# Two mixture-of-experts layers with a spectral mixer and windowed attention

A Trainium2 kernel in Tile, and a series of changes to it. Each change is traced through the code, then its result is given.

The kernel handles 16 sequences of 512 tokens with features on the 128 partitions. In the first phase four `mixer_stream` generators, one for each half of the even and odd sequences, run four mixer layers per half, while a feed generator emits routing (`prep0`, `prep1`) and experts (`loop0`, `loop1`). A Python loop over turns interleaves the emission: every stream, once its first `p * LAG` turns are over, takes one step per turn, 41 steps per sequence, and `due` meters the feed steps. The feed hands `z`, `g0` and `last` to the streams through `given`, and the streams hand `x1[b]` back, announced by `written[b]`. Tile derives waits from the emitted code order and from the slots of each tag; the second phase then runs windowed softmax attention per sequence and multiplies in the expert gate `g1`.

## The inputs

The reference program's inputs, by name, type and shape:

~~~text
L0_attn_x: float32 [16, 512, 128]
L0_attn_ln1_w: float32 [4, 128]
L0_attn_ln1_b: float32 [4, 128]
L0_attn_attn_w: float32 [4, 128, 384]
L0_attn_attn_b: float32 [4, 384]
L0_attn_aproj_w: float32 [4, 128, 128]
L0_attn_aproj_b: float32 [4, 128]
L0_attn_ln2_w: float32 [4, 128]
L0_attn_ln2_b: float32 [4, 128]
L0_attn_fc_w: float32 [4, 128, 512]
L0_attn_fc_b: float32 [4, 512]
L0_attn_mproj_w: float32 [4, 512, 128]
L0_attn_mproj_b: float32 [4, 128]
L0_ffn_router_w: float32 [8, 128]
L0_ffn_w_gate: float32 [8, 128, 256]
L0_ffn_w_up: float32 [8, 128, 256]
L0_ffn_w_down: float32 [8, 256, 128]
L1_attn_W_qkv: float32 [128, 3072]
L1_attn_W_out: float32 [1024, 128]
L1_ffn_router_weight: float32 [32, 128]
L1_ffn_router_bias: float32 [32]
L1_ffn_gate_w: float32 [32, 64, 128]
L1_ffn_up_w: float32 [32, 64, 128]
L1_ffn_down_w: float32 [32, 128, 64]
L1_ffn_shared_gate_w: float32 [128, 128]
L1_ffn_shared_up_w: float32 [128, 128]
L1_ffn_shared_down_w: float32 [128, 128]
~~~

## The kernel

This version passes the check below.

~~~python
import math
from contextlib import ExitStack
import numpy as np
import concourse.bass as bass
import concourse.tile as tile
from concourse import mybir
from concourse._compat import with_exitstack
F32 = mybir.dt.float32
AF = mybir.ActivationFunctionType
ALU = mybir.AluOpType
AX = mybir.AxisListType
P = 128
NB = 16
S = 512
T = S // 2
NBLK = S // P
L = 4
NE0, HID0, K0 = 8, 256, 2
NE1, K1, NG, KG = 32, 4, 4, 2
NCH = 8
DH = 64
EPS = 1e-5
BIG = 1e30
MAGIC = 12582912.0
TWO_PI_BELOW = 6.283185
STEPS_M, STEPS_0, STEPS_1 = 41, 9, 18
LAG = 8
C_DHT, C_CEN, C_ID, C_TURN, C_TURN0, C_LAST, C_DESC, C_MEAN, C_MEAN0, C_G = (
    *range(0, 768, 128), 768, 800, 801, 802
)
C_END = C_G + S
V_AB, V_FB, V_LN1W, V_LN1B, V_PB, V_LN2W, V_LN2B, V_MB, V_END = 0, 3, 7, 8, 9, 10, 11, 12, 13
W_QKV, W_PROJ, W_FC, W_MP, W_END = 0, 3, 4, 8, 12
B_Q, B_K, B_O, B_END = 0, 1, 2, 3
SWAP = [(i + 16) % 32 for i in range(32)]
@with_exitstack
def recurrent_kernel(ctx: ExitStack, tc: tile.TileContext, a, out):
    nc = tc.nc
    const = ctx.enter_context(tc.tile_pool(name="const", bufs=1))
    dram = ctx.enter_context(tc.tile_pool(name="dram", bufs=1, space=bass.MemoryType.DRAM))
    wl = ctx.enter_context(tc.tile_pool(name="wl", bufs=L))
    wf = ctx.enter_context(tc.tile_pool(name="wf", bufs=1))
    small = ctx.enter_context(tc.tile_pool(name="small", bufs=4))
    cst = const.tile([P, C_END], F32, name="cst")
    nc.sync.dma_start(cst, a["cst"])
    rw0 = const.tile([P, NE0], F32, name="rw0")
    nc.sync.dma_start(rw0, a["rw0"])
    vec = const.tile([P, L, V_END], F32, name="vec")
    nc.sync.dma_start(vec, a["vec"])
    lw = []
    for l in range(L):
        t = wl.tile([P, W_END, P], F32, tag="lw", name=f"lw{l}")
        nc.sync.dma_start(t, a["lw"][l])
        lw.append(t)
    rw1 = const.tile([P, NE1], F32, name="rw1")
    nc.sync.dma_start(rw1, a["rw1"])
    rb1 = const.tile([P, NE1], F32, name="rb1")
    nc.sync.dma_start(rb1, a["rb1"])
    msk = const.tile([P, 2 * P], F32, name="msk")
    nc.sync.dma_start(msk, a["msk"])
    dht = cst[:, C_DHT : C_DHT + P]
    centre = cst[:, C_CEN : C_CEN + P]
    ident = cst[:, C_ID : C_ID + P]
    mean_col = cst[:, C_MEAN : C_MEAN + 1]
    basis = cst[:, C_TURN : C_TURN + P]
    basis0 = cst[:, C_TURN0 : C_TURN0 + P]
    mean_col0 = cst[:, C_MEAN0 : C_MEAN0 + 1]
    last_row = cst[:, C_LAST : C_LAST + P]
    filt = cst[:, C_G : C_G + S]
    def desc(n):
        return cst[:, C_DESC + 32 - n : C_DESC + 32]
    nhalf = const.tile([P, NBLK], F32, name="nhalf")
    nc.gpsimd.memset(nhalf, -0.5)
    x1, xn1, g1 = (
        [dram.tile([P, S], F32, name=f"{n}_{b}", tag=f"{n}_{b}") for b in range(NB)] for n in ("x1", "xn1", "g1")
    )
    gd0 = [dram.tile([NE0, S], F32, name=f"gd0_{b}", tag=f"gd0_{b}") for b in range(NB)]
    gd1 = [dram.tile([NE1, S], F32, name=f"gd1_{b}", tag=f"gd1_{b}") for b in range(NB)]
    turned = const.tile([P, L, 2], F32, name="turned")
    quarter = const.tile([P, 1], F32, name="quarter")
    nc.gpsimd.memset(quarter, 0.25)
    normed = [const.tile([P, T], F32, name=f"normed{p}") for p in range(4)]
    for t in normed:
        nc.gpsimd.memset(t, 1.0)
    def fold(l, pa, pc, pool):
        w, v = lw[l], vec[:, l, :]
        tr = pool.tile([P, 12, T], F32, tag=f"big{l}", name=f"wt{l}").rearrange("p a b -> p (a b)")
        pb = pa(f"pb{l}")
        for j in range(3):
            nc.tensor.matmul(
                pb[:, j : j + 1], lhsT=w[:, W_QKV + j, :], rhs=v[:, V_LN1B : V_LN1B + 1], start=True, stop=True
            )
        for j in range(4):
            nc.tensor.matmul(
                pb[:, 3 + j : 4 + j], lhsT=w[:, W_FC + j, :], rhs=v[:, V_LN2B : V_LN2B + 1], start=True, stop=True
            )
        for j, c in enumerate((V_PB, V_MB)):
            nc.tensor.matmul(pb[:, 8 + j : 9 + j], lhsT=basis, rhs=v[:, c : c + 1], start=True, stop=True)
        bias = small.tile([P, 7], F32, tag="bias", name=f"bias{l}")
        nc.vector.tensor_add(bias, pb[:, :7], v[:, V_AB : V_AB + 7])
        nc.vector.tensor_copy(turned[:, l, :], pb[:, 8:10])
        for first, at, n, c in ((W_QKV, 0, 3, V_LN1W), (W_FC, 3, 4, V_LN2W)):
            blk = w[:, first : first + n, :].rearrange("p j m -> p (j m)")
            nc.vector.tensor_scalar_mul(blk, blk, v[:, c : c + 1])
            diag = tr[:, at * P : (at + n) * P]
            for j in range(n):
                nc.vector.tensor_scalar_mul(diag[:, j * P : (j + 1) * P], ident, bias[:, at + j : at + j + 1])
            pw = pc(f"pw{l}{n}")
            nc.tensor.matmul(pw[:, : n * P], lhsT=basis0, rhs=blk, start=True, stop=False)
            nc.tensor.matmul(pw[:, : n * P], lhsT=last_row, rhs=diag, start=False, stop=True)
            nc.vector.tensor_copy(blk, pw[:, : n * P])
        pt = pa(f"pt{l}")
        nc.tensor.matmul(pt[:, :P], lhsT=w[:, W_PROJ, :], rhs=dht, start=True, stop=True)
        nc.scalar.copy(tr[:, 7 * P : 8 * P], pt[:, :P])
        pt = pc(f"pm{l}")
        for j in range(4):
            nc.tensor.transpose(pt[:, j * P : (j + 1) * P], w[:, W_MP + j, :], ident)
        nc.scalar.copy(tr[:, 8 * P : 12 * P], pt)
        for j0, n, first in ((7, 1, W_PROJ), (8, 4, W_MP)):
            pt = pa(f"pu{l}{n}")
            for j in range(n):
                nc.tensor.matmul(
                    pt[:, j * P : (j + 1) * P],
                    lhsT=tr[:, (j0 + j) * P : (j0 + j + 1) * P],
                    rhs=basis,
                    start=True,
                    stop=True,
                )
            nc.vector.tensor_copy(w[:, first : first + n, :].rearrange("p j m -> p (j m)"), pt[:, : n * P])
    def norm(src, dst, sq, bank, name, xs=None, p="e"):
        if xs is not None:
            xc = bank(f"xc_{name}")
            nc.tensor.matmul(xc, lhsT=centre, rhs=src, start=True, stop=True)
            nc.scalar.activation(sq, xc, AF.Square)
            nc.scalar.copy(xs, xc)
        else:
            nc.scalar.activation(sq, src, AF.Square)
        pv = bank(f"pv_{name}")
        n = src.shape[-1] // P
        for k in range(n):
            nc.tensor.matmul(
                pv[:, k : k + 1],
                lhsT=sq[:, k * P : (k + 1) * P],
                rhs=mean_col if xs is not None else mean_col0,
                start=True,
                stop=True,
            )
        yield
        ve = small.tile([P, NBLK], F32, tag=f"ve{p}", name=f"ve_{name}", bufs=2)
        nc.vector.tensor_scalar_add(ve[:, :n], pv[:, :n], EPS)
        rs = small.tile([P, NBLK], F32, tag=f"rs{p}", name=f"rs_{name}", bufs=2)
        nc.gpsimd.tensor_tensor(rs[:, :n], in0=ve[:, :n], in1=nhalf[:, :n], op=ALU.pow)
        bc = bank(f"bc_{name}")
        for k in range(n):
            nc.tensor.matmul(
                bc[:, k * P : (k + 1) * P],
                lhsT=rs[:, k : k + 1].to_broadcast([P, P]),
                rhs=ident,
                start=True,
                stop=True,
            )
        if xs is not None:
            nc.vector.tensor_mul(dst, bc[:, : n * P], xs)
        else:
            nc.vector.tensor_mul(dst[: P - 1], bc[: P - 1, : n * P], src[: P - 1])
        yield
    def first_max(dst, work, ng, n, name):
        m = small.tile([P, ng], F32, tag="tkm", name=f"m_{name}")
        nc.vector.tensor_reduce(m, work, axis=AX.X, op=ALU.max)
        c = small.tile([P, ng, n], F32, tag="tkc", name=f"c_{name}")
        nc.vector.tensor_tensor(c, work, m.unsqueeze(2).to_broadcast([P, ng, n]), op=ALU.is_equal)
        nc.vector.tensor_tensor(c, c, desc(n).unsqueeze(1).to_broadcast([P, ng, n]), op=ALU.mult)
        cm = small.tile([P, ng], F32, tag="tkn", name=f"cm_{name}")
        nc.vector.tensor_reduce(cm, c, axis=AX.X, op=ALU.max)
        nc.vector.tensor_tensor(dst, c, cm.unsqueeze(2).to_broadcast([P, ng, n]), op=ALU.is_equal)
        return m
    def drop(work, oh):
        nc.vector.scalar_tensor_tensor(work, in0=oh, scalar=-3.0e38, in1=work, op0=ALU.mult, op1=ALU.add)
    def top_k(mask, work, ng, n, k, name):
        first_max(mask, work, ng, n, f"{name}0")
        last = mask
        for i in range(1, k):
            drop(work, last)
            last = small.tile([P, ng, n], F32, tag="tko", name=f"oh_{name}{i}")
            first_max(last, work, ng, n, f"{name}{i}")
            nc.vector.tensor_add(mask, mask, last)
    def to_rows(gates, n, gd, pool, bank, name):
        pg = bank(f"pt_{name}")
        for k in range(NBLK):
            nc.tensor.transpose(pg[:n, k * P : (k + 1) * P], gates[:, k, :], ident)
        gt = pool.tile([n, S], F32, tag=f"gt{n}", name=f"gt_{name}", bufs=1)
        nc.scalar.copy(gt, pg[:n, :])
        nc.sync.dma_start(gd, gt)
    def prep0(b, pool, ps, given, kept):
        name = f"e{b}"
        x = pool.tile([P, S], F32, tag="x", name=f"x_{name}", bufs=2)
        nc.sync.dma_start(x, a["xT"][:, b * S : (b + 1) * S])
        xn = pool.tile([P, S], F32, tag="xn", name=f"xn_{name}", bufs=2)
        sq = pool.tile([P, S], F32, tag="h", name=f"sq_{name}", bufs=3)
        xs = pool.tile([P, S], F32, tag="h", name=f"xs_{name}", bufs=3)
        yield from norm(x, xn, sq, ps["b"], name, xs)
        pz = ps["b"](f"pz_{name}")
        nc.tensor.matmul(pz, lhsT=basis, rhs=xn, start=True, stop=True)
        z = pool.tile([P, S], F32, tag="z", name=f"z_{name}", bufs=4)
        nc.scalar.copy(z, pz)
        last = small.tile([P, L, 3], F32, tag="last", name=f"last_{name}", bufs=6)
        given[b] = [z, None, last]
        pl = ps["b"](f"pl_{name}")
        for k in range(NBLK):
            nc.tensor.matmul(
                pl[:, k * NE0 : (k + 1) * NE0], lhsT=xn[:, k * P : (k + 1) * P], rhs=rw0, start=True, stop=True
            )
        plv = pl[:, : NBLK * NE0].rearrange("p (k e) -> p k e", e=NE0)
        work = small.tile([P, NBLK, NE0], F32, tag="wk0", name=f"wk_{name}", bufs=1)
        nc.vector.tensor_copy(work, plv)
        sg = small.tile([P, NBLK, NE0], F32, tag="sg0", name=f"sg_{name}", bufs=1)
        nc.scalar.activation(sg, work, AF.Sigmoid)
        mask = small.tile([P, NBLK, NE0], F32, tag="mk0", name=f"mk_{name}", bufs=1)
        top_k(mask, work, NBLK, NE0, K0, f"{name}tk")
        yield
        nc.vector.tensor_mul(sg, sg, mask)
        den = small.tile([P, NBLK], F32, tag="den", name=f"den_{name}")
        nc.vector.tensor_reduce(den, sg, axis=AX.X, op=ALU.add)
        nc.vector.tensor_scalar_add(den, den, 1e-10)
        nc.vector.reciprocal(den, den)
        nc.vector.tensor_tensor(sg, sg, den.unsqueeze(2).to_broadcast([P, NBLK, NE0]), op=ALU.mult)
        to_rows(sg, NE0, gd0[b], pool, ps["b"], name)
        yield
        kept[0, b] = xn
    def loop0(b, pool, ps, given, kept):
        name, xn = f"e{b}", kept.pop((0, b))
        acc = ps["acc"](f"acc_{name}")
        for e in range(NE0):
            w = wf.tile([P, 6, P], F32, tag="ew0", name=f"w_{name}{e}", bufs=3)
            nc.sync.dma_start(w, a["ew0"][e])
            gb = wf.tile([P, S], F32, tag="gb", name=f"gb_{name}{e}", bufs=3)
            nc.sync.dma_start(gb, gd0[b][e : e + 1, :].to_broadcast([P, S]))
            xg = pool.tile([P, S], F32, tag="xg", name=f"xg_{name}{e}", bufs=2)
            nc.vector.tensor_mul(xg, gb, xn)
            for c in range(HID0 // P):
                pg = ps["g"](f"pg_{name}{e}{c}")
                nc.tensor.matmul(pg, lhsT=w[:, c, :], rhs=xn, start=True, stop=True)
                pu = ps["u"](f"pu_{name}{e}{c}")
                nc.tensor.matmul(pu, lhsT=w[:, 2 + c, :], rhs=xg, start=True, stop=True)
                h = pool.tile([P, S], F32, tag="h", name=f"h_{name}{e}{c}", bufs=3)
                nc.scalar.activation(h, pg, AF.Silu)
                nc.vector.tensor_mul(h, pu, h)
                nc.tensor.matmul(
                    acc,
                    lhsT=w[:, 4 + c, :],
                    rhs=h,
                    start=(e == 0 and c == 0),
                    stop=(e == NE0 - 1 and c == HID0 // P - 1),
                )
            yield
        g0 = pool.tile([P, S], F32, tag="g0", name=f"g0_{name}", bufs=4)
        nc.scalar.activation(g0, acc, AF.Silu)
        given[b][1] = g0
        yield
    def route1(b, xn, pool, bank, name):
        pl = bank(f"pl_{name}")
        for k in range(NBLK):
            nc.tensor.matmul(
                pl[:, k * NE1 : (k + 1) * NE1], lhsT=xn[:, k * P : (k + 1) * P], rhs=rw1, start=True, stop=True
            )
        shape = [P, NBLK, NE1]
        sc = small.tile(shape, F32, tag="sc1", name=f"sc_{name}", bufs=1)
        nc.scalar.activation(sc, pl[:, : NBLK * NE1].rearrange("p (k e) -> p k e", e=NE1), AF.Sigmoid)
        sfc = small.tile(shape, F32, tag="sf1", name=f"sfc_{name}", bufs=1)
        nc.vector.tensor_tensor(sfc, sc, rb1.unsqueeze(1).to_broadcast(shape), op=ALU.add)
        gv = sfc.rearrange("p k (g i) -> p (k g) i", g=NG)
        n8 = NE1 // NG
        oh = small.tile([P, NBLK * NG, n8], F32, tag="oh1", name=f"oh_{name}", bufs=1)
        m1 = first_max(oh, gv, NBLK * NG, n8, f"{name}ga")
        rest = small.tile([P, NBLK * NG, n8], F32, tag="re1", name=f"re_{name}", bufs=1)
        nc.vector.scalar_tensor_tensor(rest, in0=oh, scalar=-3.0e38, in1=gv, op0=ALU.mult, op1=ALU.add)
        gs = small.tile([P, NBLK, NG], F32, tag="gs1", name=f"gs_{name}", bufs=1)
        gsf = gs.rearrange("p k g -> p (k g)")
        nc.vector.tensor_reduce(gsf, rest, axis=AX.X, op=ALU.max)
        nc.vector.tensor_add(gsf, gsf, m1)
        yield
        gm = small.tile([P, NBLK, NG], F32, tag="gm1", name=f"gm_{name}", bufs=1)
        top_k(gm, gs, NBLK, NG, KG, f"{name}gb")
        nc.vector.tensor_tensor(
            gv, gv, gm.rearrange("p k g -> p (k g)").unsqueeze(2).to_broadcast([P, NBLK * NG, n8]), op=ALU.mult
        )
        mask = small.tile(shape, F32, tag="mk1", name=f"mk_{name}", bufs=1)
        top_k(mask, sfc, NBLK, NE1, K1, f"{name}ge")
        nc.vector.tensor_mul(sc, sc, mask)
        den = small.tile([P, NBLK], F32, tag="den", name=f"den_{name}")
        nc.vector.tensor_reduce(den, sc, axis=AX.X, op=ALU.add)
        nc.vector.tensor_scalar_add(den, den, 1e-20)
        nc.vector.reciprocal(den, den)
        nc.vector.tensor_scalar_mul(den, den, 2.5)
        nc.vector.tensor_tensor(sc, sc, den.unsqueeze(2).to_broadcast(shape), op=ALU.mult)
        to_rows(sc, NE1, gd1[b], pool, bank, name)
        yield
    def prep1(b, pool, ps, written, kept):
        name = f"m{b}"
        while written[b] < 2:
            yield
        x = pool.tile([P, S], F32, tag="x", name=f"x_{name}", bufs=2)
        nc.sync.dma_start(x, x1[b])
        xn = pool.tile([P, S], F32, tag="xm", name=f"xn_{name}", bufs=2)
        sq = pool.tile([P, S], F32, tag="h", name=f"sq_{name}", bufs=3)
        xs = pool.tile([P, S], F32, tag="h", name=f"xs_{name}", bufs=3)
        yield from norm(x, xn, sq, ps["b"], name, xs)
        nc.sync.dma_start(xn1[b], xn)
        yield from route1(b, xn, pool, ps["b"], name)
        kept[1, b] = xn
    def loop1(b, pool, ps, kept):
        name, xn = f"m{b}", kept.pop((1, b))
        acc = ps["acc"](f"acc_{name}")
        for c in range(NE1 // 2 + 1):
            shared = c == NE1 // 2
            w = wf.tile([P, 3, P], F32, tag="ew1", name=f"w_{name}{c}", bufs=4)
            nc.sync.dma_start(w, a["ew1"][c])
            pg = ps["g"](f"pg_{name}{c}")
            nc.tensor.matmul(pg, lhsT=w[:, 0, :], rhs=xn, start=True, stop=True)
            pu = ps["u"](f"pu_{name}{c}")
            nc.tensor.matmul(pu, lhsT=w[:, 1, :], rhs=xn, start=True, stop=True)
            h = pool.tile([P, S], F32, tag="h", name=f"h_{name}{c}", bufs=3)
            nc.scalar.activation(h, pg, AF.Silu)
            nc.vector.tensor_mul(h, pu, h)
            if not shared:
                gb = wf.tile([P, S], F32, tag="gb", name=f"gb_{name}{c}", bufs=3)
                for i in range(2):
                    nc.sync.dma_start(
                        gb[i * DH : (i + 1) * DH, :], gd1[b][2 * c + i : 2 * c + i + 1, :].to_broadcast([DH, S])
                    )
                nc.vector.tensor_mul(h, gb, h)
            nc.tensor.matmul(acc, lhsT=w[:, 2, :], rhs=h, start=(c == 0), stop=shared)
            yield
        g = pool.tile([P, S], F32, tag="x", name=f"g_{name}", bufs=2)
        nc.scalar.activation(g, acc, AF.Silu)
        nc.sync.dma_start(g1[b], g)
        yield
    def mixer_layer(l, s, big, A, filt, last, bank, pool, name, p):
        first, last = last
        w = lw[l]
        qkv = big.rearrange("p (i c) t -> p i c t", c=4)
        sq, h, z = big[:, 1, :], normed[p], big[:, 0, :]
        yield from norm(s, h, sq, bank, f"{name}a", p=p)
        raw, steps, turns = qkv[:, :, 0, :], qkv[:, :, 1, :], qkv[:, :, 3, :]
        pq = bank(f"pq_{name}")
        for i in range(3):
            nc.tensor.matmul(pq[:, i * T : (i + 1) * T], lhsT=w[:, W_QKV + i, :], rhs=h, start=True, stop=True)
        pq = pq[:, : 3 * T].rearrange("p (i t) -> p i t", t=T)
        nc.scalar.copy(raw, pq)
        for i in range(3):
            nc.sync.dma_start(qkv[8:, i, 2, :], qkv[: P - 8, i, 0, :])
            nc.sync.dma_start(qkv[:8, i, 2, :], qkv[P - 8 :, i, 0, :])
        nc.scalar.activation(turns, pq, AF.Identity, bias=quarter, scale=1.0 / (2.0 * math.pi))
        for i, n in ((0, 2), (2, 1)):
            at = slice(i, i + n)
            d = (raw[:, at, 1:T], raw[:, at, 0 : T - 1])
            nc.gpsimd.tensor_sub(steps[:, at, 1:T], *(d if i else d[::-1]))
            if not first:
                d = (raw[:, at, 0:1], last[:, at].unsqueeze(2))
                nc.gpsimd.tensor_sub(steps[:, at, 0:1], *(d if i else d[::-1]))
        if first:
            nc.gpsimd.memset(steps[:, :, 0:1], 0.0)
            nc.gpsimd.tensor_copy(last.unsqueeze(2), raw[:, :, T - 1 : T])
        yield
        n = A[:, 0:3, :]
        nc.vector.tensor_scalar_add(n, turns, MAGIC)
        nc.vector.scalar_tensor_tensor(turns, in0=n, scalar=-MAGIC, in1=turns, op0=ALU.add, op1=ALU.subtract)
        for at, scale in ((slice(0, 3, 2), -TWO_PI_BELOW), (slice(1, 2), TWO_PI_BELOW)):
            nc.scalar.activation(turns[:, at, :], turns[:, at, :], AF.Sin, scale=scale)
        yield
        q, k, vv = (qkv[:, i, :, :] for i in range(3))
        g = pool.tile([P, T], F32, tag=f"gm{p}", name=f"g_{name}", bufs=1)
        nc.gpsimd.tensor_mul(A[:, 3, :], q[:, 0, :], k[:, 3, :])
        for i, op in ((1, "add"), (2, "sub"), (3, "sub")):
            nc.gpsimd.tensor_mul(g, q[:, i, :], k[:, 3 - i, :])
            getattr(nc.gpsimd, f"tensor_{op}")(A[:, 3, :], A[:, 3, :], g)
        def pairs(m):
            pr = pool.tile([P, 4, T], F32, tag=f"pr{p}", name=f"pr_{name}{m}", bufs=1)
            if m == 0:
                nc.vector.tensor_mul(pr, q, k)
                nc.vector.tensor_sub(pr[:, 0:2, :], pr[:, 0:2, :], pr[:, 2:4, :])
            else:
                if m == 1:
                    parts = ((slice(0, 4, 2), slice(1, 4, 2)), (slice(1, 4, 2), slice(0, 4, 2)))
                else:
                    parts = ((slice(0, 2), slice(2, 4)), (slice(2, 4), slice(0, 2)))
                for j, (i0, i1) in enumerate(parts):
                    nc.vector.tensor_mul(pr[:, 2 * j : 2 * j + 2, :], q[:, i0, :], k[:, i1, :])
                nc.vector.tensor_add(pr[:, 0:2, :], pr[:, 0:2, :], pr[:, 2:4, :])
            return pr[:, 0, :], pr[:, 1, :]
        p0, p1 = pairs(0)
        nc.vector.tensor_sub(A[:, 0, :], p0, p1)
        p0, p1 = pairs(1)
        nc.vector.tensor_add(A[:, 1, :], p0, p1)
        p0, p1 = pairs(2)
        nc.vector.tensor_sub(A[:, 2, :], p1, p0)
        nc.vector.tensor_mul(A, A, vv)
        nc.vector.tensor_add(A[:, 0:2, :], A[:, 0:2, :], A[:, 2:4, :])
        yield
        py = bank(f"py_{name}")[:, :T]
        for i in range(2):
            nc.tensor.matmul(py, lhsT=dht, rhs=A[:, i, :], start=(i == 0), stop=(i == 1))
        nc.vector.tensor_mul(z, py, filt)
        po = bank(f"po_{name}")[:, :T]
        nc.tensor.matmul(po, lhsT=w[:, W_PROJ, :], rhs=z, start=True, stop=True)
        s1 = pool.tile([P, T], F32, tag=f"s{p}", name=f"s1_{name}", bufs=2)
        nc.vector.scalar_tensor_tensor(
            s1, in0=po, scalar=turned[:, l, 0:1], in1=s, op0=ALU.add, op1=ALU.add
        )
        yield
        yield from norm(s1, h, sq, bank, f"{name}b", p=p)
        hid = A
        pf = bank(f"pf_{name}")
        for j in range(4):
            nc.tensor.matmul(pf[:, j * T : (j + 1) * T], lhsT=w[:, W_FC + j, :], rhs=h, start=True, stop=True)
        nc.scalar.activation(hid, pf.rearrange("p (j t) -> p j t", t=T), AF.Gelu)
        yield
        pm = bank(f"pm_{name}")[:, :T]
        for j in range(4):
            nc.tensor.matmul(pm, lhsT=w[:, W_MP + j, :], rhs=hid[:, j, :], start=(j == 0), stop=(j == 3))
        s2 = pool.tile([P, T], F32, tag=f"s{p}", name=f"s2_{name}", bufs=2)
        nc.vector.scalar_tensor_tensor(
            s2, in0=pm, scalar=turned[:, l, 1:2], in1=s1, op0=ALU.add, op1=ALU.add
        )
        yield
        return s2
    def mixer_stream(seqs, half, pool, bank, p, given, written):
        at = slice(half * T, (half + 1) * T)
        for b in seqs:
            name = f"f{b}h{half}"
            while b not in given:
                yield
            z, _, last = given[b]
            s = z[:, at]
            for l in range(L):
                big = pool.tile([P, 12, T], F32, tag=f"big{p}", name=f"big_{name}l{l}")
                A = pool.tile([P, 4, T], F32, tag=f"A{p}", name=f"A_{name}l{l}")
                s = yield from mixer_layer(
                    l, s, big, A, filt[:, at], (half == 0, last[:, l, :]), bank, pool, f"{name}l{l}", p
                )
            while given[b][1] is None:
                yield
            x = pool.tile([P, T], F32, tag=f"xe{p}", name=f"x_{name}", bufs=1)
            nc.sync.dma_start(x, a["xT"][:, b * S + half * T : b * S + (half + 1) * T])
            g0 = given[b][1][:, at]
            pn = bank(f"pn_{name}")[:, :T]
            nc.tensor.matmul(pn, lhsT=basis, rhs=s, start=True, stop=True)
            nc.vector.tensor_mul(g0, pn, g0)
            nc.gpsimd.tensor_add(x, x, g0)
            nc.sync.dma_start(x1[b][:, at], x)
            written[b] += 1
            yield
    with (
        tc.tile_pool(name="first", bufs=1) as pool,
        tc.tile_pool(name="psum1", bufs=1, space=bass.MemoryType.PSUM) as psum,
    ):
        def banks(tag, n=1, width=S):
            return lambda name: psum.tile([P, width], F32, tag=tag, name=name, bufs=n)
        ps = {t: banks(t, n) for t, n in (("b", 1), ("g", 1), ("u", 1), ("acc", 1))}
        mb = [banks(f"m{p // 2}", 1, 2 * S) for p in range(4)]
        for l in range(L):
            fold(l, ps["g"], ps["u"], pool)
        given, written = {}, [0] * NB
        mixers = [mixer_stream(range(p % 2, NB, 2), p // 2, pool, mb[p], p, given, written) for p in range(4)]
        kept = {}
        jobs = [(0, 0), (0, 1), (0, 2), (0, 3)]
        for b in range(4, NB + 4):
            jobs += ([(0, b)] if b < NB else []) + [(1, b - 4)]
        def prep(job):
            if job[0]:
                yield from prep1(job[1], pool, ps, written, kept)
            else:
                yield from prep0(job[1], pool, ps, given, kept)
        def experts():
            for _ in prep(jobs[0]):
                pass
            for i, (kind, b) in enumerate(jobs):
                before = prep(jobs[i + 1]) if i + 1 < len(jobs) else iter(())
                for _ in loop1(b, pool, ps, kept) if kind else loop0(b, pool, ps, given, kept):
                    next(before, None)
                    yield
                for _ in before:
                    yield
        feed, due = experts(), 0.0
        for _ in range(2 * STEPS_0):
            next(feed)
        for turn in range(STEPS_M * NB // 2 + 3 * LAG):
            pair = turn // STEPS_M
            rate = ((STEPS_0 if pair < 7 else 0) + (STEPS_1 if pair else 0)) / (2 * STEPS_M)
            for p in range(4):
                if 0 <= turn - p * LAG < STEPS_M * NB // 2:
                    next(mixers[p])
                due += rate
                while due >= 1.0:
                    next(feed, None)
                    due -= 1.0
        for _ in feed:
            pass
    aw = []
    for i in range(2):
        t = wl.tile([P, NCH // 2, B_END, P], F32, tag="lw", name=f"aw{i}")
        nc.sync.dma_start(t, a["aw"][i])
        aw.append(t)
    wv = wl.tile([P, NCH * P], F32, tag="lw", name="wv")
    nc.sync.dma_start(wv, a["wv"])
    def rope(w, xn, tabs, dst, pool, ps, name):
        pa = ps["pa"](f"pa_{name}")
        nc.tensor.matmul(pa, lhsT=w, rhs=xn, start=True, stop=True)
        t = pool.tile([P, S], F32, tag="t", name=f"t_{name}", bufs=3)
        nc.vector.stream_shuffle(t, pa, SWAP)
        nc.vector.tensor_mul(dst, pa, tabs[0])
        nc.gpsimd.tensor_mul(t, t, tabs[1])
        nc.gpsimd.tensor_add(dst, dst, t)
    def values(xn, h, pool, ps, name):
        v = pool.tile([P, NBLK, S], F32, tag="v", name=f"v_{name}{h}", bufs=2)
        for i in range(NBLK):
            pv = ps["pa"](f"pv_{name}{i}{h}")
            nc.tensor.matmul(
                pv, lhsT=xn[:, i * P : (i + 1) * P], rhs=wv[:, h * S : (h + 1) * S], start=True, stop=True
            )
            nc.scalar.copy(v[:, i, :], pv)
        return v
    def attention(b, rtab, pool, ps, name):
        xn = pool.tile([P, S], F32, tag="xn", name=f"xn_{name}", bufs=3)
        nc.sync.dma_start(xn, xn1[b])
        g = pool.tile([P, S], F32, tag="g", name=f"g_{name}", bufs=3)
        nc.sync.dma_start(g, g1[b])
        x = pool.tile([P, S], F32, tag="x", name=f"x_{name}", bufs=3)
        nc.sync.dma_start(x, x1[b])
        acc = ps["acc"](f"acc_{name}")
        for c in range(NCH):
            if c % 4 == 0:
                v = values(xn, c // 4, pool, ps, name)
            w = aw[c // 4][:, c % 4, :, :]
            cn = f"{name}c{c}"
            q = pool.tile([P, S], F32, tag="q", name=f"q_{cn}", bufs=2)
            rope(w[:, B_Q, :], xn, (rtab[:, 0, :], rtab[:, 1, :]), q, pool, ps, f"{cn}q")
            k = pool.tile([P, S], F32, tag="k", name=f"k_{cn}", bufs=2)
            rope(w[:, B_K, :], xn, (rtab[:, 2, :], rtab[:, 3, :]), k, pool, ps, f"{cn}k")
            po = ps["po"](f"po_{cn}")
            for j in range(NBLK // 2):
                jn = f"{cn}j{j}"
                scs = [ps["ps"](f"sc_{jn}h{hd}") for hd in range(2)]
                pe = pool.tile([P, 2, 2, 256], F32, tag="pe", name=f"pe_{jn}", bufs=3)
                nm = small.tile([P, 2, 2], F32, tag="nm", name=f"nm_{jn}")
                sm = small.tile([P, 2, 2], F32, tag="sm", name=f"sm_{jn}")
                for i in range(2):
                    wd = 2 * j + i
                    lo = 0 if wd else P
                    for hd in range(2):
                        r = slice(hd * DH, (hd + 1) * DH)
                        nc.tensor.matmul(
                            scs[hd][:, i * 256 + lo : (i + 1) * 256],
                            lhsT=q[r, wd * P : (wd + 1) * P],
                            rhs=k[r, (wd - 1) * P + lo : (wd + 1) * P],
                            start=True,
                            stop=True,
                        )
                for hd in range(2):
                    for i in range(2):
                        lo = 0 if 2 * j + i else P
                        nc.vector.tensor_tensor_reduce(
                            pe[:, hd, i, lo:],
                            scs[hd][:, i * 256 + lo : (i + 1) * 256],
                            msk[:, lo:],
                            1.0,
                            3.0e38,
                            ALU.add,
                            ALU.min,
                            nm[:, hd, i : i + 1],
                        )
                        nc.scalar.activation(
                            pe[:, hd, i, lo:],
                            pe[:, hd, i, lo:],
                            AF.Exp,
                            bias=nm[:, hd, i : i + 1],
                            scale=-1.0,
                            accum_out=sm[:, hd, i : i + 1],
                        )
                nc.vector.reciprocal(sm, sm)
                for hd in range(2):
                    for i in range(2):
                        lo = 0 if 2 * j + i else P
                        nc.gpsimd.tensor_scalar(
                            pe[:, hd, i, lo:], pe[:, hd, i, lo:], sm[:, hd, i : i + 1], 1.0, ALU.mult, ALU.mult
                        )
                first = 1 if j == 0 else 0
                ptss = []
                for hd in range(2):
                    pt = ps["pt"](f"pt_{jn}h{hd}")
                    for t in range(first, 4):
                        nc.tensor.transpose(
                            pt[:, t * P : (t + 1) * P], pe[:, hd, t // 2, (t % 2) * P : (t % 2 + 1) * P], ident
                        )
                    pts = pool.tile([P, 4, P], F32, tag="pts", name=f"pts_{jn}h{hd}", bufs=4)
                    dst = pts.rearrange("p t k -> p (t k)")[:, first * P :]
                    if hd:
                        nc.vector.tensor_copy(dst, pt[:, first * P :])
                    else:
                        nc.scalar.copy(dst, pt[:, first * P :])
                    ptss.append(pts)
                for i in range(2):
                    wd = 2 * j + i
                    for t in range(0 if wd else 1, 2):
                        for hd in range(2):
                            nc.tensor.matmul(
                                po[hd * DH : (hd + 1) * DH, wd * P : (wd + 1) * P],
                                lhsT=v[:, wd - 1 + t, c % 4 * P + hd * DH : c % 4 * P + (hd + 1) * DH],
                                rhs=ptss[hd][:, 2 * i + t, :],
                                start=(t == 0 or wd == 0),
                                stop=(t == 1),
                            )
            oc = pool.tile([P, S], F32, tag="oc", name=f"oc_{cn}", bufs=2)
            nc.scalar.copy(oc, po)
            nc.tensor.matmul(acc, lhsT=w[:, B_O, :], rhs=oc, start=(c == 0), stop=(c == NCH - 1))
        nc.vector.tensor_mul(g, acc, g)
        nc.gpsimd.tensor_add(g, g, x)
        nc.sync.dma_start(out[:, b * S : (b + 1) * S], g)
    with (
        tc.tile_pool(name="second", bufs=1) as pool,
        tc.tile_pool(name="psum2", bufs=1, space=bass.MemoryType.PSUM) as psum,
    ):
        ps = {
            tag: (lambda name, tag=tag, n=n: psum.tile([P, S], F32, tag=tag, name=name, bufs=n))
            for tag, n in (("pa", 2), ("ps", 2), ("pt", 2), ("po", 1), ("acc", 1))
        }
        rtab = pool.tile([P, 4, S], F32, name="rtab")
        nc.scalar.dma_start(rtab, a["rope"])
        for b in range(NB):
            attention(b, rtab, pool, ps, f"a{b}")
def _constants():
    h, d = np.arange(P) // 8, np.arange(P) % 8
    ang = 2.0 * np.pi * (np.outer(h, h) / 16.0 + np.outer(d, d) / 8.0)
    dht = np.cos(ang) + np.sin(ang)
    ks, kh, kd = np.fft.fftfreq(S), np.fft.fftfreq(16)[h], np.fft.fftfreq(8)[d]
    km = np.sqrt(ks[None, :] ** 2 + kh[:, None] ** 2 + kd[:, None] ** 2 + 1e-10)
    real = np.cos(np.arctan(np.log(km + 1e-10)))
    lam, t = np.arange(S) / S, np.arange(S) * 0.1
    mod = np.sin(t + lam) * np.cos(t - 2.0 * lam + 0.5 * lam**2)
    filt = real * (1.0 + 0.1 * mod)[None, :] / P
    cst = np.zeros((P, C_END), np.float64)
    cst[:, C_DHT : C_DHT + P] = dht
    cst[:, C_CEN : C_CEN + P] = np.eye(P) - 1.0 / P
    cst[:, C_ID : C_ID + P] = np.eye(P)
    cst[:, C_DESC : C_DESC + 32] = np.arange(32, 0, -1)
    r = np.full(P, -1.0 / np.sqrt(P))
    r[P - 1] += 1.0
    turn = np.eye(P) - 2.0 * np.outer(r, r) / (r @ r)
    cst[:, C_TURN : C_TURN + P] = turn
    cst[:, C_TURN0 : C_TURN0 + P - 1] = turn[:, :-1]
    cst[:, C_LAST + P - 1] = 1.0
    cst[:, C_MEAN] = 1.0 / P
    cst[:-1, C_MEAN0] = 1.0 / P
    cst[:, C_G : C_G + S] = filt
    r = np.arange(DH) % 32
    dims = np.arange(DH) // 32 * 16 + r + np.where(r < 16, 0, 16)
    inv = 1.0 / 10000.0 ** (np.arange(0, DH, 2) / DH)
    dd = np.tile(dims, 2)
    fr = inv[dd % 32][:, None] * np.arange(S)[None, :]
    sign = np.where(dd < 32, -1.0, 1.0)[:, None]
    cos, sin = np.cos(fr), np.sin(fr) * sign
    rope = np.stack([-cos / 8.0, -sin / 8.0, cos, sin], axis=1)
    i, j = np.arange(P)[:, None], np.arange(P)[None, :]
    msk = np.hstack([np.where(j >= i, 0.0, BIG), np.where(j <= i, 0.0, BIG)])
    return {
        "cst": cst.astype(np.float32),
        "rope": rope.astype(np.float32),
        "msk": msk.astype(np.float32),
    }
def _layout(i):
    def cols(v, n):
        return v.reshape(L, n, P).transpose(0, 2, 1)
    aw = i["L0_attn_attn_w"].reshape(L, P, 16, 3, 8).transpose(0, 1, 3, 2, 4)
    ab = i["L0_attn_attn_b"].reshape(L, 16, 3, 8).transpose(0, 2, 1, 3)
    lw = np.concatenate(
        [
            aw.reshape(L, P, 3, P),
            i["L0_attn_aproj_w"].reshape(L, P, 1, P),
            i["L0_attn_fc_w"].reshape(L, P, 4, P),
            i["L0_attn_mproj_w"].reshape(L, 4, P, P).transpose(0, 2, 1, 3),
        ],
        axis=2,
    )
    vec = np.concatenate(
        [cols(ab.reshape(L, 3 * P), 3), cols(i["L0_attn_fc_b"], 4)]
        + [
            cols(i[f"L0_attn_{n}"], 1)
            for n in ("ln1_w", "ln1_b", "aproj_b", "ln2_w", "ln2_b", "mproj_b")
        ],
        axis=2,
    ).transpose(1, 0, 2)
    wqkv = i["L1_attn_W_qkv"].reshape(P, 3, NCH, 2, 2, 2, 16)
    q, k = (wqkv[:, n].transpose(0, 1, 2, 4, 3, 5) for n in range(2))
    wo = i["L1_attn_W_out"].reshape(NCH, P, P).transpose(1, 0, 2)
    pack = np.stack([p.reshape(P, NCH, P) for p in (q, k)] + [wo], axis=2)
    pack = pack.reshape(P, 2, NCH // 2, B_END, P).transpose(1, 0, 2, 3, 4)
    gate0, up0 = (i[f"L0_ffn_w_{n}"].reshape(NE0, P, 2, P) for n in ("gate", "up"))
    down0 = i["L0_ffn_w_down"].reshape(NE0, 2, P, P).transpose(0, 2, 1, 3)
    gate1, up1 = (i[f"L1_ffn_{n}_w"].reshape(NE1 // 2, P, P).transpose(0, 2, 1) for n in ("gate", "up"))
    down1 = i["L1_ffn_down_w"].transpose(0, 2, 1).reshape(NE1 // 2, P, P)
    experts = np.stack([gate1, up1, down1], axis=2).reshape(NE1 // 2, P, 3 * P)
    shared = np.concatenate([i[f"L1_ffn_shared_{n}_w"].T for n in ("gate", "up", "down")], axis=1)[None]
    return {
        "xT": i["L0_attn_x"].reshape(NB * S, P).T,
        "lw": lw,
        "vec": vec,
        "aw": pack,
        "wv": i["L1_attn_W_qkv"][:, 2 * NCH * P :],
        "rw0": i["L0_ffn_router_w"].T,
        "ew0": np.stack([gate0, up0, down0], axis=2).reshape(NE0, P, 6 * P),
        "rw1": i["L1_ffn_router_weight"].T,
        "rb1": np.broadcast_to(i["L1_ffn_router_bias"], (P, NE1)),
        "ew1": np.concatenate([experts, shared]),
    }
def kernel(**inputs):
    import concourse.bacc as bacc
    from concourse.bass_utils import run_bass_kernel_spmd as run
    arrays = {k: np.ascontiguousarray(v) for k, v in _layout({k: np.asarray(v) for k, v in inputs.items()}).items()}
    arrays.update({k: np.ascontiguousarray(v) for k, v in _constants().items()})
    nc = bacc.Bacc("TRN2", target_bir_lowering=False, num_devices=1)
    aps = {
        k: nc.dram_tensor(f"in_{k}", v.shape, mybir.dt.from_np(v.dtype), kind="ExternalInput").ap()
        for k, v in arrays.items()
    }
    out = nc.dram_tensor("out_T", (P, NB * S), F32, kind="ExternalOutput").ap()
    with tile.TileContext(nc, schedule_with_timeline_sim=True) as tc:
        recurrent_kernel(tc, aps, out)
    r = run(nc, [{f"in_{k}": v for k, v in arrays.items()}], core_ids=[0])
    return np.ascontiguousarray(r.results[0]["out_T"].T).reshape(NB, S, P)
~~~

## The check

Each version is built for the chip and then run in the instruction-level simulator with its race detector on. The run must end, and the outputs must be finite and agree with the reference within bounds. A version can fail by a data race (a PSUM bank conflict among them), a semaphore race, a deadlock, NaN or inf, wrong values, a read of memory that it has not written, or a refusal by the build. The simulator fills memory that was never written with NaN and refuses most reads of bytes that still belong to an earlier tile. Tile gives a tile its slot at its first write; tiles of one tag take their slots in the order in which the code first writes them, while other ready work may be reordered; a deadlock over slots is found when the kernel is built.

## Change 1, to the kernel above

~~~diff
--- before.py
+++ after.py
@@ -24,7 +24,7 @@
 MAGIC = 12582912.0
 TWO_PI_BELOW = 6.283185
 STEPS_M, STEPS_0, STEPS_1 = 41, 9, 18
-LAG = 8
+LAG = 5
 C_DHT, C_CEN, C_ID, C_TURN, C_TURN0, C_LAST, C_DESC, C_MEAN, C_MEAN0, C_G = (
     *range(0, 768, 128), 768, 800, 801, 802
 )
@@ -298,7 +298,7 @@
     def prep1(b, pool, ps, written, kept):
         name = f"m{b}"
         while written[b] < 2:
-            yield
+            yield True
         x = pool.tile([P, S], F32, tag="x", name=f"x_{name}", bufs=2)
         nc.sync.dma_start(x, x1[b])
         xn = pool.tile([P, S], F32, tag="xm", name=f"xn_{name}", bufs=2)
@@ -321,7 +321,6 @@
             nc.tensor.matmul(pu, lhsT=w[:, 1, :], rhs=xn, start=True, stop=True)
             h = pool.tile([P, S], F32, tag="h", name=f"h_{name}{c}", bufs=3)
             nc.scalar.activation(h, pg, AF.Silu)
-            nc.vector.tensor_mul(h, pu, h)
             if not shared:
                 gb = wf.tile([P, S], F32, tag="gb", name=f"gb_{name}{c}", bufs=3)
                 for i in range(2):
@@ -463,9 +462,10 @@
         given, written = {}, [0] * NB
         mixers = [mixer_stream(range(p % 2, NB, 2), p // 2, pool, mb[p], p, given, written) for p in range(4)]
         kept = {}
-        jobs = [(0, 0), (0, 1), (0, 2), (0, 3)]
-        for b in range(4, NB + 4):
-            jobs += ([(0, b)] if b < NB else []) + [(1, b - 4)]
+        jobs = [(0, b) for b in range(4)]
+        for b in range(4, NB + 4, 2):
+            jobs += [(0, b), (0, b + 1)] if b < NB else []
+            jobs += [(1, b - 4), (1, b - 3)]
         def prep(job):
             if job[0]:
                 yield from prep1(job[1], pool, ps, written, kept)
@@ -478,22 +478,23 @@
                 before = prep(jobs[i + 1]) if i + 1 < len(jobs) else iter(())
                 for _ in loop1(b, pool, ps, kept) if kind else loop0(b, pool, ps, given, kept):
                     next(before, None)
-                    yield
-                for _ in before:
-                    yield
-        feed, due = experts(), 0.0
+                    yield False
+                yield from (bool(waits) for waits in before)
+        feed = experts()
         for _ in range(2 * STEPS_0):
             next(feed)
-        for turn in range(STEPS_M * NB // 2 + 3 * LAG):
+        due, turn, going = 0.0, 0, 4
+        while going:
             pair = turn // STEPS_M
             rate = ((STEPS_0 if pair < 7 else 0) + (STEPS_1 if pair else 0)) / (2 * STEPS_M)
+            going = 4
             for p in range(4):
-                if 0 <= turn - p * LAG < STEPS_M * NB // 2:
-                    next(mixers[p])
+                if turn >= p * LAG and next(mixers[p], mixers) is mixers:
+                    going -= 1
                 due += rate
-                while due >= 1.0:
-                    next(feed, None)
+                while due >= 1.0 and not next(feed, True):
                     due -= 1.0
+            turn += 1
         for _ in feed:
             pass
     aw = []
~~~

The change lowers `LAG` to 5, reorders `jobs` in pairs, makes waiting `prep1` steps leave `due` unspent, runs the mixers until all end, and drops one `tensor_mul` from `loop1`. Two things are to be checked: whether each `g0` tile's first write can obtain a slot without blocking the reads that free it, and whether `h` holds the gated product of `pg` and `pu` when `acc` accumulates it.

The tag `g0` has `bufs=4`, so `g0_e4` takes over the slot of `g0_e0`. In turns 41 to 81 the feed runs 54 steps, and the ninth, which writes `g0_e4`, is emitted in turn 47. Stream 0 reads `g0_e0` in turn 40 and stream 2, delayed by 2 × 5 turns, in turn 50. That later read needs stream 2's own tiles, the bank `m1` and the earlier `z` and `last`; the waiting write holds only `acc`, a feed bank. The read proceeds and frees the slot.

In `loop1` one matmul writes `pg`, another writes `pu`, and `nc.scalar.activation(h, pg, AF.Silu)` writes `h`. The diff removes `nc.vector.tensor_mul(h, pu, h)`, the line that read `pu`. For `c` from 0 to 15 `h` is scaled by `gb` alone, and for the shared chunk 16 by nothing, before `acc` takes it. All 17 chunks therefore sum Silu of the gate without the up projection. `g` is Silu of that sum, goes to `g1[b]`, and multiplies the attention result of every sequence, so the outputs are finite and wrong.

Verdict: it gives wrong values.

Result: the version gave wrong values.

~~~text
output 0 (16, 512, 128): relative error 1.003e+00 (under 2e-2 is asked for); farthest at (5, 419, 10): 28.02129364013672 for -4217.79345703125
~~~

## Change 2, to the kernel above

~~~diff
--- before.py
+++ after.py
@@ -463,9 +463,10 @@
         given, written = {}, [0] * NB
         mixers = [mixer_stream(range(p % 2, NB, 2), p // 2, pool, mb[p], p, given, written) for p in range(4)]
         kept = {}
-        jobs = [(0, 0), (0, 1), (0, 2), (0, 3)]
-        for b in range(4, NB + 4):
-            jobs += ([(0, b)] if b < NB else []) + [(1, b - 4)]
+        jobs = [(0, b) for b in range(4)]
+        for b in range(4, NB + 4, 2):
+            jobs += [(0, b), (0, b + 1)] if b < NB else []
+            jobs += [(1, b - 4), (1, b - 3)]
         def prep(job):
             if job[0]:
                 yield from prep1(job[1], pool, ps, written, kept)
~~~

The change reorders `jobs` so that from sequence 4 on, two layer-0 jobs are followed by two layer-1 jobs instead of alternating singly. Two things are to be checked: whether each new `g0` tile's first write can obtain a slot without blocking the mixer reads that free it, and whether every `mixer_stream` finds `given[b]` filled in time to finish within the fixed number of turns.

Pair k means turns 41k to 41k+40. `g0` has four slots, and in pair 1 `loop0(4)` writes `g0_e4` at feed step 9, in turn 47. Its slot is read by stream 0 in turn 40 and by stream 2 in turn 56, which comes later in code. Stream 2's remaining steps use its own tiles, the bank `m1` shared with stream 3, and `z`, `last` and `g0` of older sequences. The waiting write holds `acc`, which belongs to the feed. No circle closes, and `g0_e5` against stream 3, like the `g0` writes of later pairs, has the same dependences.

A stream takes 41 steps per sequence, 8 × 41 = 328, exactly its turns, so none may be spent waiting. In pair 1 `prep1(0)` costs two waiting steps and four of its own after `loop0(5)`. In pairs 2 to 6, `prep1` gets its four steps inside `loop0(2k+3)`, so the feed stays six steps behind. For k up to 5, `given[2k+4]` is then filled at step 45 of pair k and needed in turn 41(k+2). `given[2k+3]` is filled by step 9 and needed in pair k+1, and both `g0` tiles are ready by step 24 and first read in pair k+1 or k+2. Each stream finishes all eight sequences.

Verdict: it passes the check.

Result: the version passed the check.

## Change 3, on top of change 2

~~~diff
--- before.py
+++ after.py
@@ -24,9 +24,9 @@
 MAGIC = 12582912.0
 TWO_PI_BELOW = 6.283185
 STEPS_M, STEPS_0, STEPS_1 = 41, 9, 18
-LAG = 8
-C_DHT, C_CEN, C_ID, C_TURN, C_TURN0, C_LAST, C_DESC, C_MEAN, C_MEAN0, C_G = (
-    *range(0, 768, 128), 768, 800, 801, 802
+LAG = 5
+C_DHT, C_CEN, C_ID, C_TURN, C_TURN0, C_LAST, C_DESC, C_BEFORE, C_MEAN, C_MEAN0, C_G = (
+    *range(0, 768, 128), 768, 776, 792, 793, 794
 )
 C_END = C_G + S
 V_AB, V_FB, V_LN1W, V_LN1B, V_PB, V_LN2W, V_LN2B, V_MB, V_END = 0, 3, 7, 8, 9, 10, 11, 12, 13
@@ -298,7 +298,7 @@
     def prep1(b, pool, ps, written, kept):
         name = f"m{b}"
         while written[b] < 2:
-            yield
+            yield True
         x = pool.tile([P, S], F32, tag="x", name=f"x_{name}", bufs=2)
         nc.sync.dma_start(x, x1[b])
         xn = pool.tile([P, S], F32, tag="xm", name=f"xn_{name}", bufs=2)
@@ -479,22 +479,23 @@
                 before = prep(jobs[i + 1]) if i + 1 < len(jobs) else iter(())
                 for _ in loop1(b, pool, ps, kept) if kind else loop0(b, pool, ps, given, kept):
                     next(before, None)
-                    yield
-                for _ in before:
-                    yield
-        feed, due = experts(), 0.0
+                    yield False
+                yield from (bool(waits) for waits in before)
+        feed = experts()
         for _ in range(2 * STEPS_0):
             next(feed)
-        for turn in range(STEPS_M * NB // 2 + 3 * LAG):
+        due, turn, going = 0.0, 0, 4
+        while going:
             pair = turn // STEPS_M
             rate = ((STEPS_0 if pair < 7 else 0) + (STEPS_1 if pair else 0)) / (2 * STEPS_M)
+            going = 4
             for p in range(4):
-                if 0 <= turn - p * LAG < STEPS_M * NB // 2:
-                    next(mixers[p])
+                if turn >= p * LAG and next(mixers[p], mixers) is mixers:
+                    going -= 1
                 due += rate
-                while due >= 1.0:
-                    next(feed, None)
+                while due >= 1.0 and not next(feed, True):
                     due -= 1.0
+            turn += 1
         for _ in feed:
             pass
     aw = []
~~~

The change lowers `LAG` to 5, moves column offsets in `cst` while adding `C_BEFORE`, and makes the feed loop respect waiting `prep1` steps and run until all mixers end. Two things are to be checked: whether half 0 writes each layer's `last` before half 1 reads it, and whether the columns sliced by `desc(n)` hold the descending weights that `first_max` needs.

Streams 0 and 2 work on the same sequences, 2 × `LAG` = 10 turns apart, and a layer is 10 steps. Half 0 writes `last` in the third step of a layer, and half 1 reads it in the third step of that layer, ten turns later in code. Tile orders the read after the write.

`C_DESC` is 768, and its 32 weights fill columns 768 to 799. Later lines put `1.0 / P` into 792 and 793 and `filt` from 794 on, so `desc(8)` and `desc(4)` no longer descend. All these values are positive, so a unique maximum still yields its one-hot; only exact ties are misranked.

The same overlap reaches every token at column 793. `cst[:-1, C_MEAN0] = 1.0 / P` skips row 127, which must be 0 and now keeps the weight 7. `mean_col0` is the `rhs` of the variance matmul in the mixers' `norm`, so `pv` gains 7 times the square of row 127. That row is the mean direction; the projection and its bias make it nonzero in `s1`. From the first layer's second `norm` on, `rs` is wrong, and `x1` carries that to `out`.

Verdict: it gives wrong values.

Result: the version gave wrong values.

~~~text
output 0 (16, 512, 128): relative error 2.086e-01 (under 2e-2 is asked for); farthest at (2, 192, 93): 471.68231201171875 for -1704.35302734375
~~~

## Change 4, to the kernel above

~~~diff
--- before.py
+++ after.py
@@ -295,10 +295,8 @@
         nc.vector.tensor_tensor(sc, sc, den.unsqueeze(2).to_broadcast(shape), op=ALU.mult)
         to_rows(sc, NE1, gd1[b], pool, bank, name)
         yield
-    def prep1(b, pool, ps, written, kept):
+    def prep1(b, pool, ps, kept):
         name = f"m{b}"
-        while written[b] < 2:
-            yield
         x = pool.tile([P, S], F32, tag="x", name=f"x_{name}", bufs=2)
         nc.sync.dma_start(x, x1[b])
         xn = pool.tile([P, S], F32, tag="xm", name=f"xn_{name}", bufs=2)
@@ -424,7 +422,7 @@
         )
         yield
         return s2
-    def mixer_stream(seqs, half, pool, bank, p, given, written):
+    def mixer_stream(seqs, half, pool, bank, p, given):
         at = slice(half * T, (half + 1) * T)
         for b in seqs:
             name = f"f{b}h{half}"
@@ -448,7 +446,6 @@
             nc.vector.tensor_mul(g0, pn, g0)
             nc.gpsimd.tensor_add(x, x, g0)
             nc.sync.dma_start(x1[b][:, at], x)
-            written[b] += 1
             yield
     with (
         tc.tile_pool(name="first", bufs=1) as pool,
@@ -460,15 +457,15 @@
         mb = [banks(f"m{p // 2}", 1, 2 * S) for p in range(4)]
         for l in range(L):
             fold(l, ps["g"], ps["u"], pool)
-        given, written = {}, [0] * NB
-        mixers = [mixer_stream(range(p % 2, NB, 2), p // 2, pool, mb[p], p, given, written) for p in range(4)]
+        given = {}
+        mixers = [mixer_stream(range(p % 2, NB, 2), p // 2, pool, mb[p], p, given) for p in range(4)]
         kept = {}
         jobs = [(0, 0), (0, 1), (0, 2), (0, 3)]
         for b in range(4, NB + 4):
             jobs += ([(0, b)] if b < NB else []) + [(1, b - 4)]
         def prep(job):
             if job[0]:
-                yield from prep1(job[1], pool, ps, written, kept)
+                yield from prep1(job[1], pool, ps, kept)
             else:
                 yield from prep0(job[1], pool, ps, given, kept)
         def experts():
@@ -480,7 +477,7 @@
                     next(before, None)
                     yield
                 for _ in before:
-                    yield
+                    pass
         feed, due = experts(), 0.0
         for _ in range(2 * STEPS_0):
             next(feed)
~~~

The change removes the `written` counter and the wait on it in `prep1`, and drains the rest of `before` without yielding between its steps. Two things are to be checked: whether both halves of `x1[b]` are written in code order ahead of the `prep1` load that reads them, and whether the feed's steps still fill `given[b]` before each `mixer_stream` needs it.

Stream 0 writes the first half of `x1[0]` in its 41st step, in turn 40. Stream 2 starts 16 turns later and writes the second half in turn 56. The feed spends 18 steps in turns 0 to 40 on `loop0(2)` and `loop0(3)`. Its 19th step falls in turn 41, where `experts` calls `next(before, None)` for the first time beside `loop0(4)`, and `before` is `prep1(0)`. With the `while written[b] < 2` loop gone, that call emits `nc.sync.dma_start(x, x1[b])` at once.

In code the load thus follows the first half's store and precedes the second half's by 15 turns. Tile derives dependences from code order, so nothing makes the load wait for stream 2. It reads columns 256 to 511 of `x1[0]`, 128 × 256 elements, while that memory has never been written, and finds NaN there.

`given` stays in time: `prep0` has four yields and fits into its neighbour's 9 or 18 steps. `given[5]`, for example, is filled at step 30 after turn 0 and needed in turn 90, when over 72 steps have been issued. The unwritten half of `x1[0]` decides.

Verdict: it produces NaN or inf.

Result: the version produced NaN or inf.

~~~text
NonfiniteError: x1_0_91 has 32768 nan elements, 50%
~~~

## Change 5, on top of change 2

~~~diff
--- before.py
+++ after.py
@@ -24,7 +24,7 @@
 MAGIC = 12582912.0
 TWO_PI_BELOW = 6.283185
 STEPS_M, STEPS_0, STEPS_1 = 41, 9, 18
-LAG = 8
+LAG = 5
 C_DHT, C_CEN, C_ID, C_TURN, C_TURN0, C_LAST, C_DESC, C_MEAN, C_MEAN0, C_G = (
     *range(0, 768, 128), 768, 800, 801, 802
 )
@@ -479,22 +479,23 @@
                 before = prep(jobs[i + 1]) if i + 1 < len(jobs) else iter(())
                 for _ in loop1(b, pool, ps, kept) if kind else loop0(b, pool, ps, given, kept):
                     next(before, None)
-                    yield
-                for _ in before:
-                    yield
-        feed, due = experts(), 0.0
+                    yield False
+                yield from (bool(waits) for waits in before)
+        feed = experts()
         for _ in range(2 * STEPS_0):
             next(feed)
-        for turn in range(STEPS_M * NB // 2 + 3 * LAG):
+        due, turn, going = 0.0, 0, 4
+        while going:
             pair = turn // STEPS_M
             rate = ((STEPS_0 if pair < 7 else 0) + (STEPS_1 if pair else 0)) / (2 * STEPS_M)
+            going = 4
             for p in range(4):
-                if 0 <= turn - p * LAG < STEPS_M * NB // 2:
-                    next(mixers[p])
+                if turn >= p * LAG and next(mixers[p], mixers) is mixers:
+                    going -= 1
                 due += rate
-                while due >= 1.0:
-                    next(feed, None)
+                while due >= 1.0 and not next(feed, True):
                     due -= 1.0
+            turn += 1
         for _ in feed:
             pass
     aw = []
~~~

The change lowers `LAG` to 5, replaces the fixed turn count with a loop that runs until all mixers end, and spends `due` only when a feed step returns a false value. Two things are to be checked: whether half 0 writes each layer's `last` before half 1 reads it, and whether the bare `yield` in `prep1` lets both loops advance until `written[b]` reaches 2.

Half 0 copies `raw` into `last` in the third step of each layer, and half 1 reads `last` in its third step. The two streams are 2 × 5 = 10 turns apart, so the write is emitted ten turns ahead, provided stream 0 never pauses. In pair k (turns 41k to 41k+40), k from 1 to 6, the feed fills `given[2k+3]` at step 3 and, for k up to 5, `given[2k+4]` at step 39, and sets the `g0` tiles of 2k+2 and 2k+3 at steps 9 and 18. The streams want these in pair k+1 or k+2, so no stream waits and the distance of ten holds.

The bare `yield` gives `None`. `next(before, None)` discards it, and `bool(waits)` turns it into `False`, so `due` falls and the inner loop ends below 1.0; every stream then takes its step. `prep1(2k-2)` is first called at step 10. `written` reaches 2 in turn 41k+9, with 12 steps issued; steps 13 to 18 give six calls, and five complete `prep1`. In pair 7 `prep1(12)` waits while all streams already hold their `given`. When `going` is 0 every `written[b]` is 2, so the final drain ends.

Verdict: it passes the check.

Result: the version passed the check.

## Change 6, on top of change 5

~~~diff
--- before.py
+++ after.py
@@ -298,7 +298,7 @@
     def prep1(b, pool, ps, written, kept):
         name = f"m{b}"
         while written[b] < 2:
-            yield
+            yield True
         x = pool.tile([P, S], F32, tag="x", name=f"x_{name}", bufs=2)
         nc.sync.dma_start(x, x1[b])
         xn = pool.tile([P, S], F32, tag="xm", name=f"xn_{name}", bufs=2)
@@ -463,10 +463,9 @@
         given, written = {}, [0] * NB
         mixers = [mixer_stream(range(p % 2, NB, 2), p // 2, pool, mb[p], p, given, written) for p in range(4)]
         kept = {}
-        jobs = [(0, b) for b in range(4)]
-        for b in range(4, NB + 4, 2):
-            jobs += [(0, b), (0, b + 1)] if b < NB else []
-            jobs += [(1, b - 4), (1, b - 3)]
+        jobs = [(0, 0), (0, 1), (0, 2), (0, 3)]
+        for b in range(4, NB + 4):
+            jobs += ([(0, b)] if b < NB else []) + [(1, b - 4)]
         def prep(job):
             if job[0]:
                 yield from prep1(job[1], pool, ps, written, kept)
~~~

The change makes `prep1` yield `True` while it waits, so those steps leave `due` unspent, and restores the order of `jobs` that alternates layer-0 and layer-1 work singly. Two things are to be checked: whether the mixers can always raise `written[b]` to 2 while the feed waits, and whether feed steps issued on accumulated `due` keep the `x` and `g0` slots obtainable in code order.

A waiting `prep1` reached through `yield from` makes `next(feed, True)` true, so the inner `while` stops and the `for p` loop steps the next stream. For `prep1(b)` the streams need `z` and `g0` of `b`, set when `loop0(b)` ended, several jobs earlier. In the first case `loop0(4)` ends in turn 47, the feed reports waiting from turn 48, and stream 2 raises `written[0]` to 2 in turn 50. The feed never holds what a stream lacks.

By then `due` is 3.84, and three feed steps follow at once. The tag `x` has two slots. Each loaded `x` is read by the `centre` matmul emitted in the same step as its load, and each `g_m` by the store to `g1[b]` right after its Silu, so a burst places no write ahead of the read that frees its slot.

`g0_e4` is written in turn 47 and needs stream 2's read of `g0_e0` in turn 50; that read depends on the stream's own tiles and bank `m1`, while the write holds `acc`. `g0_e5` comes in turn 71, after reads in turns 45 and 55. In pairs 2 to 6 the feed trails by four to seven steps, and both reads precede each write.

Verdict: it passes the check.

Result: the version passed the check.

## Change 7, on top of change 2

~~~diff
--- before.py
+++ after.py
@@ -24,7 +24,7 @@
 MAGIC = 12582912.0
 TWO_PI_BELOW = 6.283185
 STEPS_M, STEPS_0, STEPS_1 = 41, 9, 18
-LAG = 8
+LAG = 5
 C_DHT, C_CEN, C_ID, C_TURN, C_TURN0, C_LAST, C_DESC, C_MEAN, C_MEAN0, C_G = (
     *range(0, 768, 128), 768, 800, 801, 802
 )
@@ -298,7 +298,7 @@
     def prep1(b, pool, ps, written, kept):
         name = f"m{b}"
         while written[b] < 2:
-            yield
+            yield True
         x = pool.tile([P, S], F32, tag="x", name=f"x_{name}", bufs=2)
         nc.sync.dma_start(x, x1[b])
         xn = pool.tile([P, S], F32, tag="xm", name=f"xn_{name}", bufs=2)
~~~

The change lowers `LAG` to 5, which also shortens the fixed turn count, and makes `prep1` yield `True` while it waits, with the feed loop unchanged. Two things are to be checked: whether each `mixer_stream` completes all its sequences within its fixed number of steps, spending none waiting on `given`, and whether half 0 writes each layer's `last` before half 1 reads it.

The loop has 328 + 15 = 343 turns, and the window `0 <= turn - p * LAG < STEPS_M * NB // 2` gives each stream 328 calls. A sequence yields 4 × 10 + 1 = 41 times, and 8 × 41 = 328, so no call is spare. The value `True` is discarded by `next(before, None)` and by `for _ in before`, whose bare `yield` passes on `None`, so waiting steps cost `due`.

In pair k (turns 41k to 41k+40), k from 1 to 6, `prep1(2k-2)` runs beside `loop0(2k+3)`, steps 10 to 18. Stream 2 sets `written` to 2 in turn 41k+9, after 12 steps; six calls remain and five are needed. All 54 steps are then loop work. `given[2k+3]` is filled at step 3, for k up to 5 `given[2k+4]` at step 39, and both `g0` by step 18, while the streams ask for them in pair k+1 or k+2. No stream waits.

The half-1 stream therefore stays exactly 2 × 5 = 10 turns behind half 0, one layer's length. `last` is written and read in the same third step of a layer, so each write stands ten turns before its read in code, and Tile orders them.

Verdict: it passes the check.

Result: the version passed the check.
